# A change to a kernel

A Trainium2 kernel in Tile. Each change is traced through the code before it is run; then its result is given, and at the end why.

## The inputs

From the reference program:

~~~python
kernel_name = 'mk_gnn_preln_d1_gnn_r8_98e71b'
_drawn_inputs = setup_inputs
def setup_inputs(seed: int=0):
    np.random.seed(seed)
    _w = jnp.asarray
    def _rec_inputs():
        import jax
        import jax.numpy as jnp
        _gk = jax.random.key(seed)
        x = -0.0005121 + 1.001 * jax.random.normal(jax.random.fold_in(_gk, 1), (12500, 64), jnp.float32)
        _s = jax.random.randint(jax.random.fold_in(_gk, 2), (100000,), 0, 12500, jnp.int32)
        _d = jax.random.randint(jax.random.fold_in(_gk, 3), (100000,), 0, 12500, jnp.int32)
        _loop = jnp.arange(12500, dtype=jnp.int32)
        src = jnp.concatenate([_s, _d, _loop])
        dst = jnp.concatenate([_d, _s, _loop])
        _o = jnp.argsort(dst, stable=True)
        src = src[_o]
        dst = dst[_o]
        edge_weight1 = jax.random.uniform(jax.random.fold_in(_gk, 12), (212500, 1), jnp.float32, 0.0, 0.999999)
        return (x, src, dst, edge_weight1)
    x, src, dst, edge_weight1 = _rec_inputs()
    def _L0_gnn_setup():
        import jax, jax.numpy as jnp
        import numpy as np
        N_NODES = 6250
        N_EDGES = 100000
        NODE_NF = 64
        HIDDEN_NF = 128
        def _linear_params(key, fan_in, fan_out):
            kw, kb = jax.random.split(key)
            bound = 1.0 / np.sqrt(fan_in)
            W = jax.random.uniform(kw, (fan_in, fan_out), minval=-bound, maxval=bound, dtype=jnp.float32)
            b = jax.random.uniform(kb, (fan_out,), minval=-bound, maxval=bound, dtype=jnp.float32)
            return (W, b)
        key = jax.random.key(seed)
        ks = jax.random.split(key, 8)
        h = jax.random.normal(ks[0], (N_NODES, NODE_NF), dtype=jnp.float32)
        row = jax.random.randint(ks[1], (N_EDGES,), 0, N_NODES)
        col = jax.random.randint(ks[2], (N_EDGES,), 0, N_NODES)
        dist = jax.random.uniform(ks[3], (N_EDGES, 1), dtype=jnp.float32)
        eW1, eb1 = _linear_params(ks[4], 2 * NODE_NF + 1, HIDDEN_NF)
        eW2, eb2 = _linear_params(ks[5], HIDDEN_NF, HIDDEN_NF)
        nW1, nb1 = _linear_params(ks[6], HIDDEN_NF + NODE_NF, HIDDEN_NF)
        nW2, nb2 = _linear_params(ks[7], HIDDEN_NF, NODE_NF)
        return {'h': h, 'row': row, 'col': col, 'dist': dist, 'eW1': eW1, 'eb1': eb1, 'eW2': eW2, 'eb2': eb2, 'nW1': nW1, 'nb1': nb1, 'nW2': nW2, 'nb2': nb2}
    _L0_gnn_all = _L0_gnn_setup()
    _L0_gnn_in = {k: v for k, v in _L0_gnn_all.items() if k in ('eW1', 'eb1', 'eW2', 'eb2', 'nW1', 'nb1', 'nW2', 'nb2')}
    del _L0_gnn_all
    return {'x': x, 'src': src, 'dst': dst, 'edge_weight1': edge_weight1, 'L0_gnn_eW1': _L0_gnn_in['eW1'], 'L0_gnn_eb1': _L0_gnn_in['eb1'], 'L0_gnn_eW2': _L0_gnn_in['eW2'], 'L0_gnn_eb2': _L0_gnn_in['eb2'], 'L0_gnn_nW1': _L0_gnn_in['nW1'], 'L0_gnn_nb1': _L0_gnn_in['nb1'], 'L0_gnn_nW2': _L0_gnn_in['nW2'], 'L0_gnn_nb2': _L0_gnn_in['nb2']}
def setup_inputs(seed=0):
    import zlib
    import numpy as np
    out = dict(_drawn_inputs(seed))
    spreads = {}
    factors = {'edge_weight1': 43.543, 'L0_gnn_eb1': 2.706, 'L0_gnn_nb1': 4.602}
    for name, (base, spread) in spreads.items():
        noise = np.random.default_rng([zlib.crc32(name.encode()), seed]).standard_normal(out[name].shape)
        drawn = base * np.exp(spread * noise) if base else spread * noise
        out[name] = jnp.asarray(drawn.astype(out[name].dtype))
    for name, factor in factors.items():
        out[name] = (out[name] * factor).astype(out[name].dtype)
    return out
~~~

## The kernel

This version passes the check below. Parts that the changes do not touch are left out, as marked.

~~~python
import functools
import itertools
from contextlib import ExitStack
import concourse.bass as bass
import concourse.tile as tile
from concourse import mybir
from concourse._compat import with_exitstack
from concourse.masks import make_identity
F32 = mybir.dt.float32
F16 = mybir.dt.float16
BF16 = mybir.dt.bfloat16
I32 = mybir.dt.int32
# ... lines 13 to 15 left out
PSUM = bass.MemoryType.PSUM
DRAM = bass.MemoryType.DRAM
P = 128
L = 125
# ... lines 20 to 30 left out
G = 4
# ... lines 32 to 35 left out
ENDS = [P * sum(n for n, _, _ in LEVELS[: w + 1]) for w in range(len(LEVELS))]
SURE = [end - spare for end, (_, _, spare) in zip(ENDS, LEVELS)]
# ... lines 38 to 44 left out
def rows_of(ap, parts):
    return bass.AP(tensor=ap.tensor, offset=ap.offset, ap=[[0, parts], [1, ap.shape[-1]]])
@with_exitstack
def tile_gnn(ctx: ExitStack, tc: tile.TileContext, x, src, dst, ew, eW1, eb1, eW2, eb2, nW1, nb1, nW2, nb2, out):
    nc = tc.nc
    N, D = x.shape
    H = eW2.shape[0]
    E = src.shape[0]
    assert D == 64 and H == P and N % L == 0
    NB = N // L
    assert NB % G == 0 and NB <= P
    NP = -(-E // PAIR)
# ... lines 57 to 59 left out
    const = ctx.enter_context(tc.tile_pool(name="const", bufs=1))
    dram = ctx.enter_context(tc.tile_pool(name="dram", bufs=1, space=DRAM))
    q = dram.tile([(NB * CAP + 1) * P, W], F32, name="q")
    zeros = const.tile([ZP, P * G * W // ZP], F32, name="zeros")
    nc.gpsimd.memset(zeros, 0.0)
    quads = q[: NB * ROWS, :].rearrange("(b s) w -> b (s w)", s=G * ROWS)
    fills = [
        (w, B, r)
        for w, (_, _, spare) in enumerate(LEVELS)
        for r in range(SURE[w], ENDS[w], P)
        for B in range(0, NB // G, ZB)
    ]
    ready_at = {w: FILL0 + FILL_EACH * i + FILL_LATE for i, (w, _, _) in enumerate(fills)}
    filled = {w: [] for w in ready_at}
    def fill(w, B, r):
        part = quads[B : B + ZB, r * G * W : min(r + P, ENDS[w]) * G * W].rearrange("b (r n) -> r b n", r=ZP)
        i = nc.scalar.dma_start(part, zeros[:, None, : part.shape[-1]].to_broadcast(list(part.shape))).ins
# ... lines 77 to 79 left out
        filled[w].append(i.name)
    def rows16(dma, to, of):
        for part in (slice(0, 112), slice(112, L)):
# ... lines 83 to 85 left out
    x_rows = x.rearrange("(l b) d -> l b d", b=NB)
# ... lines 87 to 96 left out
    nodes_i = const.tile([P, L], I32, name="nodes_i")
    nc.gpsimd.iota(nodes_i, pattern=[[1, L]], base=1, channel_multiplier=0)
# ... lines 99 to 102 left out
    nodes1 = const.tile([P, L], F32, name="nodes1")
    nc.vector.tensor_copy(nodes1, nodes_i)
    w1 = const.tile([P, 2, H], F32, name="w1")
    w1n = const.tile([P, H], F32, name="w1n")
    for a in range(2):
        half = slice(a * D, (a + 1) * D)
        nc.gpsimd.dma_start(w1[half, :, :], eW1[: 2 * D, :].rearrange("(s k) f -> k s f", s=2))
        nc.gpsimd.dma_start(w1n[half, :], nW1[:D, :])
# ... lines 111 to 113 left out
    nc.gpsimd.dma_start(w1d, rows_of(eW1[2 * D : 2 * D + 1, :], P))
# ... lines 115 to 117 left out
    nc.gpsimd.dma_start(w1g, nW1[D:, :])
    w2n = const.tile([P, D], F32, name="w2n")
# ... lines 120 to 122 left out
    b2r = const.tile([1, G, H], F32, name="b2r")
    nc.gpsimd.dma_start(b2r, bass.AP(tensor=eb2.tensor, offset=eb2.offset, ap=[[0, 1], [0, G], [1, H]]))
    eb2r = b2r[:, 0, :]
    nb2b = const.tile([P, D], F32, name="nb2b")
    nc.gpsimd.dma_start(nb2b, rows_of(nb2, P))
    same = const.tile([P, 1], F32, name="same")
# ... lines 129 to 131 left out
    nc.vector.tensor_scalar(plus, plus, -float(3 * 2**22), None, op0=OP.add)
    nc.vector.scalar_tensor_tensor(same, plus, -32.0, part, op0=OP.mult, op1=OP.add)
    nc.vector.tensor_scalar(plus, same, float(WL + 1), None, op0=OP.is_equal)
    nc.vector.scalar_tensor_tensor(same, plus, -1e6, same, op0=OP.mult, op1=OP.add)
    ones = const.tile([1, P], F32, name="ones")
    nc.vector.memset(ones, 1.0)
    before = const.tile([P, P], BF16, name="before")
    nc.vector.tensor_scalar(before, ahead_i, 0.0, float(G), op0=OP.is_gt, op1=OP.mult)
    rest = const.tile([P, P], BF16, name="rest")
    nc.vector.tensor_scalar(rest, ahead_i, 0.5, float(G), op0=OP.is_lt, op1=OP.mult)
    early = const.tile([P, TB, TB], F32, name="early")
    nc.vector.tensor_scalar(early, early_i, 0.0, float(G), op0=OP.is_gt, op1=OP.mult)
    flag_i = const.tile([1, 1], I32, name="flag_i")
    bad = const.tile([P, 2], F32, name="bad")
    nc.vector.memset(bad, 0.0)
    ta = dram.tile([P * NB, H], F32, name="ta")
    tb = dram.tile([P * NB, H], F32, name="tb")
    dests = dram.tile([NP, NQR, 2, QR], BF16, name="dests")
# ... lines 150 to 156 stand in the diff
                nc.tensor.matmul(ab[:, a, i * H : i * H + H], hr[half, i, :], w1[half, s, :], start=True, stop=True)
        to = to.rearrange("l (i a) h -> l a i h", a=2)
        nc.scalar.copy(to, ab[:, :, : G // 2 * H].rearrange("l a (i h) -> l a i h", h=H))
    hd = dram.tile([P, NB // 2, P], F32, name="hd")
    zd = dram.tile([P, NB // G, 2, G // 2, L], F32, name="zd")
    bkB = const.tile([P, NP, 2 * TB], BF16, name="bkB")
    numbers = const.tile([P, NB, TB], BF16, name="numbers")
    nc.vector.tensor_copy(numbers, nodes1[:, :NB, None].to_broadcast([P, NB, TB]))
    locE = const.tile([P, 2 * TB, NP], F32, name="locE")
    offE = const.tile([P, 2 * TB, NP], F32, name="offE")
    base_i = const.tile([1, NP], I32, name="base_i")
    NW = 3
    wins = [const.tile([P, 2, 2, H], F32, name=f"win{i}") for i in range(NW)]
    for win in wins:
        nc.vector.memset(win, 0.0)
    def extra_rows(dma):
        dma(tb0[:FRONT], zeros[:FRONT, :H])
        for win in wins:
            for i, row in enumerate((eW1[2 * D : 2 * D + 1, :], eb1)):
                of = bass.AP(tensor=row.tensor, offset=row.offset, ap=[[0, 2], [0, 2], [1, H]])
                for a in range(2):
                    dma(win[a * 32 + WL + i :: 64, :, a, :], of)
    out_rows = out.rearrange("(l b) d -> l b d", b=NB)
    def nodes_in(B, sb):
        b = B * G
        xr = sb.tile([L, G, D], F32, name="xr")
        rows16(nc.sync.dma_start, xr, x_rows[:, b : b + G, :])
        nc.gpsimd.tensor_tensor(xr, xr, nb2b[:L, None, :].to_broadcast([L, G, D]), op=OP.add)
# ... lines 185 to 204 stand in the diff
    unsent = []
# ... lines 206 to 215 stand in the diff
        yield
# ... lines 217 to 223 stand in the diff
        os_ = sb.tile([L, G, D], F32, name="os")
        nc.vector.tensor_tensor(os_, o, xr, op=OP.add)
        unsent.append((out_rows[:, b : b + G, :], os_))
    NQ = 4
    ld = ctx.enter_context(tc.tile_pool(name="ld", bufs=2))
    wk = ctx.enter_context(tc.tile_pool(name="wk", bufs=2))
# ... lines 230 to 245 stand in the diff
        mine = cnt.tile([P, NB, TB], F32, name="mine")
        sums = []
        blk, lists = {}, {}
        nblocks = -(-E // BLK)
        needed = [min(w for w, (_, end, _) in enumerate(LEVELS) if s < end) for s in range(nblocks)]
        def load_rows(s):
            if s < nblocks:
                p, g = s // 2, s % 2
                if g == 0:
                    bc = ld.tile([P, 2, QR], BF16, name="bc")
                    lists[p] = [bc, None]
                bc, _ = lists[p]
                if g == 0 or p == 0:
                    m = 1 if p == 0 else 2
                    r = dests[p, 0, g]
                    of = bass.AP(tensor=r.tensor, offset=r.offset, ap=[[2 * QR, NQR], [0, 32], [1, m * QR]])
                    nc.sync.dma_start(bc[:, g : g + m].rearrange("p g e -> p (g e)"), of)
                blk[s] = [bc[:, g]]
        def windows(p):
            table, front, end = (tb, FRONT, NB * P) if 2 * p >= EARLY else (tb0, 0, NE * P)
            if p == 0:
                table, end = tb0[: FRONT + G * P], G * P
            assert 2 * p < EARLY or len(done_b) == NB // G
# ... lines 269 to 299 left out
        def count(s):
            if s < nblocks:
# ... lines 302 to 305 left out
                oh = wk.tile([P, NB, TB], BF16, name="oh")
                nc.vector.tensor_tensor(
                    oh, numbers, buckets[:, None, :].to_broadcast([P, NB, TB]), op=OP.is_equal
                )
                each = wk.tile([P, NB], BF16, name="each")
                with nc.allow_low_precision("whole numbers up to eight"):
                    nc.vector.tensor_reduce(each, oh, AX.X, OP.add)
                if not whole:
                    nc.vector.tensor_scalar(pick, bc, same, plus, op0=OP.is_equal, op1=OP.add)
                elif g == 0:
                    nc.vector.tensor_scalar(lists[p][1], lists[p][0], same, plus, op0=OP.is_equal, op1=OP.add)
# ... lines 317 to 319 left out
            if s > 0:
                nc.tensor.matmul(full, rest, sums.pop(), start=False, stop=True, skip_group_check=True)
            limits = [(SURE[w], OP.is_gt) for w in ready_at if s == ready_at[w]]
            closed = s > 0 and (s == nblocks or needed[s] != needed[s - 1])
            if closed:
                limits.append((SURE[needed[s - 1]], OP.is_lt))
            if s == nblocks:
                limits.append((ROWS, OP.is_gt))
            if limits:
                u = wk.tile([P, NB], F32, name="u")
# ... lines 330 to 339 left out
            sums.append(each)
# ... lines 341 to 349 left out
                pre = wk.tile([P, 2 * TB], F32, name="pre")
                nc.vector.tensor_reduce(pre.rearrange("p (g t) -> p g t", g=2), eq, AX.X, OP.add)
                nc.vector.tensor_tensor(offE[:, :, p], offE[:, :, p], pre, op=OP.add)
            yield
            nc.vector.tensor_tensor(mine, oh, full[:, :, None].to_broadcast([P, NB, TB]), op=OP.mult)
            rank = wk.tile([P, TB], F32, name="rank")
            nc.vector.tensor_reduce(rank, mine.rearrange("p b t -> p t b"), AX.X, OP.add)
            to = top.tile([P, TB], I32, name="to")
            nc.vector.scalar_tensor_tensor(
                to, rank, float(G * ROWS - 1), offE[:, g * TB : (g + 1) * TB, p], op0=OP.min, op1=OP.add
            )
            blk[s].append(to)
            yield
        def send(s):
            p, g = s // 2, s % 2
            assert p in scaled
            _, win, pick, to = blk.pop(s)
            n = min(BLK, E - s * BLK)
# ... lines 368 to 374 stand in the diff
                        at = slice(64 * i, 64 * i + 64)
                        nc.tensor.matmul(
# ... lines 377 to 383 stand in the diff
                ]
# ... lines 385 to 391 stand in the diff
                    nc.scalar.copy(qs[:, ts, :k, H:], at[:, :, :, None].to_broadcast(list(at.shape) + [W - H]))
                for a in range(2):
                    for t in range(2):
                        j = 4 * i + 2 * a + t
                        if j >= nt:
                            continue
                        k = min(P, n - j * P)
                        ins = nc.gpsimd.indirect_dma_start(
                            out=q[:],
                            out_offset=bass.IndirectOffsetOnAxis(ap=to[:k, j : j + 1], axis=0),
                            in_=qs[:k, t, a, :],
                            in_offset=None,
                        ).ins
                        tc.declare_no_dep(ins, group="rows", reason="each edge has a row of its own")
                        tc.declare_no_dep(ins, group="loads", reason="loaded ranks were full before")
                        for w in filled:
                            if s < ready_at[w]:
                                tc.declare_no_dep(ins, group=f"fills{w}", reason="ranks before the empty slots")
# ... lines 410 to 416 left out
        def send_all(s0, s1):
            for s in range(s0, s1):
# ... lines 419 to 422 left out
                for j, _ in enumerate(itertools.zip_longest(send(s), count(s + 1))):
                    pending[needed[s]] -= j == PIECES - 1
                    yield
        batches = [(w, B, n) for w, (n, _, _) in enumerate(LEVELS) for B in range(NB // G)]
        flat = [(w, B, n) for w, B, n in batches for _ in range(n)]
        steps = [list(dict.fromkeys(flat[i : i + 2])) for i in range(0, len(flat), 2)]
        assert all(sum(n for _, _, n in s) == 2 for s in steps)
        U = 2 * G
        PIECES = 1 + TB // G
        pending = [needed.count(w) for w in range(len(LEVELS))]
        batch, st = {}, {}
        def fetch(k):
            if k >= len(steps):
                return
            qt = ld2.tile([P, U, W], F32, name="qt")
            for c, same in itertools.groupby(steps[k], lambda x: x[0]):
                same = list(same)
                _, B, n = same[0]
                i, m = steps[k].index(same[0]), len(same)
                at = q[B * G * ROWS + G * (ENDS[c] - n * P), :]
# ... lines 443 to 447 left out
                for later in range(c + 1, len(LEVELS)):
                    tc.declare_no_dep(ins, group=f"rows{later}", reason="these ranks were full before")
# ... lines 450 to 452 left out
            st[k] = {"qt": qt}
        def s_a(k):
            st[k]["a"] = [rows_of_a(c, B) for c, B, _ in steps[k]]
        def rows_of_a(c, B):
            while B not in done_a:
                next(feed)
            if c == len(LEVELS) - 1 and not ndp:
                kept.clear()
                keeping.close()
                holding.close()
                for name, bufs in (("nd_in", 8), ("nd", 2), ("al", 6)):
                    ndp.append(work.enter_context(tc.tile_pool(name=name, bufs=bufs, side="right")))
            a = kept.get(B)
            if a is None:
                if lap and not ndp and B <= LAST_KEPT:
                    a = kept[B] = lap[0].tile([P, G, H], F32, name=f"al{B}")
                elif ndp:
                    a = ndp[2].tile([P, G, H], F32, name="a_last")
                else:
                    a = ld2.tile([P, G, H], F32, name="a", bufs=NQ)
                nc.sync.dma_start(a, ta_buckets[:, B * G : B * G + G])
            return a
        def of(k):
            n = steps[k][0][2]
            return st[k]["qt"], st[k]["a"], [(u % n * G + u // n, u // n) for u in range(U)]
# ... lines 478 to 484 stand in the diff
            st[k]["lr"] = lr
        def s_one_t(k):
            oneT = sw.tile([L, U, P], F32, name="oneT")
            nc.vector.tensor_scalar(oneT, st[k].pop("lr")[:L], part1[:L, :], None, op0=OP.is_equal)
            st[k]["oneT"] = oneT
# ... lines 490 to 496 stand in the diff
                    skip_group_check=True,
                )
            for b, same in itertools.groupby(range(U), lambda u: tiles[u][1]):
                same = list(same)
                cols = slice(same[0], same[-1] + 1)
                nc.tensor.matmul(
                    pt[:, cols, :], a[b // G][:L, b % G, :], oneT[:, cols, :], start=False, stop=True,
                    skip_group_check=True,
                )
            e1 = sw.tile([P, U, P], F32, name="e1")
            nc.scalar.activation(e1, pt, AF.Silu)
            st[k]["e1"] = e1
        def s_one(k):
            qt, _, _ = of(k)
            n = steps[k][0][2]
            wide = [P, U // n, n, L]
            loc = qt[:, :, H : H + 1].rearrange("p (j b) w -> p b j w", j=n)
            one = sw.tile([P, U, L], F32, name="one")
            nc.vector.tensor_tensor(
                one.rearrange("p (b j) l -> p b j l", j=n),
                nodes1[:, None, None, :].to_broadcast(wide),
                loc.to_broadcast(wide),
                op=OP.is_equal,
            )
            st[k]["one"] = one
            fetch(k + NQ)
            for c, B, _ in steps[k]:
# ... lines 524 to 537 stand in the diff
                )
            e2 = sw.tile([P, U, H], F32, name="e2")
            nc.scalar.activation(e2, p2, AF.Silu)
# ... lines 541 to 552 stand in the diff
            if half < n - 1:
# ... lines 554 to 560 stand in the diff
                nc.vector.tensor_tensor(v, v, seg, op=OP.add)
            if c == len(LEVELS) - 1:
                tails.append(B)
            if half == 1:
                st.pop(k)
        def tick():
            for t in list(going):
                t[1] += 1
                if next(t[0], 0) == 0:
# ... lines 570 to 582 stand in the diff
            xs = xs[:, :n, :]
            wide = [P, n, D]
            mean = fp.tile([P, NE], F32, name="mean")[:, :n]
            nc.vector.tensor_reduce(mean, xs, AX.X, OP.add)
            nc.vector.tensor_scalar(mean, mean, 1.0 / D, None, op0=OP.mult)
            cen = fp1.tile([P, NE, D], F32, name="cen")[:, :n]
            nc.vector.tensor_tensor(cen, xs, mean[:, :, None].to_broadcast(wide), op=OP.subtract)
            if early:
                nc.vector.tensor_tensor(xs, cen, cen, op=OP.mult)
            else:
                nc.scalar.activation(xs, cen, AF.Square)
            yield
            var = fp.tile([P, NE], F32, name="var")[:, :n]
            nc.vector.tensor_reduce(var, xs, AX.X, OP.add)
            nc.vector.tensor_scalar(var, var, 1.0 / D, EPS, op0=OP.mult, op1=OP.add)
            nc.scalar.activation(var, var, AF.Sqrt)
            yield
            nc.vector.reciprocal(var, var)
# ... lines 601 to 607 stand in the diff
                )
            hr = fp.tile([P, G // 2, P], F32, name="hr")
            nc.scalar.copy(hr, ht)
            return hr
        def first_rows(g):
# ... lines 613 to 619 stand in the diff
        def loaded(b0, n, xs):
            for part_ in (slice(0, 112), slice(112, L)):
                nc.sync.dma_start(xs[part_, :n, :], x_rows[part_, b0 : b0 + n, :])
            yield
        def normed(b0, n, xs):
            yield from norm(xs, n)
            yield
            ready.add(b0)
        def products(b0, g, xs):
            assert b0 in ready
            b = b0 + g
            hr = turned(xs, g)
            yield
            if b // G in FIRST_KEPT:
# ... lines 634 to 646 stand in the diff
            yield
        def turns(todo, width):
            todo, doing = [x if type(x) is tuple else (None, x) for x in todo], []
            while todo or doing:
                if todo and len(doing) < width and (todo[0][0] is None or todo[0][0] in ready):
                    doing.append(todo.pop(0)[1])
                for d in list(doing):
                    if next(d, 0) == 0:
                        doing.remove(d)
                    else:
                        yield
        def destinations():
            far = lp.tile([NP, 1], F32, name="far")
            nc.vector.tensor_scalar(far, part[:NP], NP - 1.5, float(BEYOND), op0=OP.is_gt, op1=OP.mult)
            lim = lp.tile([NP, 1], F32, name="lim")
            nc.vector.tensor_scalar(lim, part[:NP], EARLY / 2 - 0.5, float((NB - NE) * P), op0=OP.is_gt, op1=OP.mult)
            nc.vector.tensor_scalar(lim, lim, float(NE * P - SPAN), None, op0=OP.add)
            low = lp.tile([NP, 1], F32, name="low")
            nc.vector.tensor_scalar(low, part[:NP], EARLY / 2 - 0.5, -float(FRONT), op0=OP.is_lt, op1=OP.mult)
            few = lp.tile([NP, 1], F32, name="few")
            nc.vector.tensor_scalar(few, part[:NP], 0.5, -float((NE - G) * P), op0=OP.is_lt, op1=OP.mult)
            nc.vector.tensor_tensor(lim, lim, few, op=OP.add)
            yield
            nc.scalar.copy(f, dstR)
            assert -(-LAST // QR) == 2 * NQR - 1
            nc.vector.tensor_scalar(fv[:, 2 * NQR - 1, :], fv[:, 2 * NQR - 1, :], far, None, op0=OP.add)
            base = lp.tile([NP, 1], F32, name="base")
            nc.vector.tensor_tensor(lo, fv[:, :, 0], steps15[:NP], op=OP.subtract)
            nc.vector.tensor_reduce(base, lo, AX.X, OP.min)
            nc.vector.tensor_scalar(base, base, lim, low, op0=OP.min, op1=OP.max)
            nc.vector.tensor_scalar(lo, steps15[:NP], base, None, op0=OP.add)
            for g in range(2):
                nc.vector.tensor_tensor(
                    rowsD[:, :, g, :],
                    fv[:, NQR * g : NQR * (g + 1), :],
                    lo[:, NQR * g : NQR * (g + 1), None].to_broadcast([NP, NQR, QR]),
                    op=OP.subtract,
                )
# ... lines 685 to 697 stand in the diff
                yield
        def sources(p0, p1):
            v, loc = srcE[:, :, p0:p1], locE[:, :, p0:p1]
            nc.vector.tensor_scalar(loc, v, 0.5 - NB / 2 - (NB + 1), 1.0 / NB, op0=OP.add, op1=OP.mult)
            nc.vector.tensor_scalar(loc, loc, float(3 * 2**22), None, op0=OP.add)
            nc.vector.tensor_scalar(loc, loc, -float(3 * 2**22), None, op0=OP.add)
            yield
            nc.vector.tensor_scalar(loc, loc, 1.0, None, op0=OP.add)
            nc.vector.scalar_tensor_tensor(bkE[:, :, p0:p1], loc, -float(NB), v, op0=OP.mult, op1=OP.add)
            if p1 < NP:
                nc.vector.tensor_copy(bkB[:, p0:p1, :], bkE[:, :, p0:p1].rearrange("p t k -> p k t"))
            yield
            if p1 == NP:
                end = (nblocks - 1) % 2 * TB
                nt, k = divmod(E - (nblocks - 1) * BLK, P)
                over = lp.tile([P, 1], F32, name="over")
                nc.vector.tensor_scalar(over, part, k - 0.5, 1000.0, op0=OP.is_gt, op1=OP.mult)
# ... lines 715 to 728 left out
        def checks():
            ends = lp.tile([NP, 2, 2 * NQR], F32, name="ends")
            for i, (op, sign, limit) in enumerate(((OP.max, 1.0, WL - 0.5), (OP.min, -1.0, 0.5))):
# ... lines 732 to 737 left out
        def groups():
            starts = list(range(0, NB, CH))
            size = lambda b0: min(CH, NB - b0)
            of = [(b0, size(b0), xss[i % len(xss)]) for i, b0 in enumerate(starts)]
            todo = [loaded(*of[0]), loaded(*of[1]), normed(*of[0])]
            for i, b0 in enumerate(starts):
                if i + 2 < len(starts):
                    todo.append((b0, loaded(*of[i + 2])))
# ... lines 746 to 751 left out
        qsp = holding.enter_context(tc.tile_pool(name="qs", bufs=8, side="right"))
        eap = holding.enter_context(tc.tile_pool(name="ea", bufs=1, side="right"))
        feeding = ExitStack()
        fp = feeding.enter_context(tc.tile_pool(name="fp", bufs=3, side="right"))
        fp1 = feeding.enter_context(tc.tile_pool(name="fp1", bufs=1, side="right"))
        xss = [fp1.tile([P, CH, D], F32, name=f"xs{i}") for i in range(3)]
        for xs in xss:
            nc.gpsimd.memset(xs, 0.0)
        with tc.tile_pool(name="lists", bufs=1, side="right") as lp:
            x0 = lp.tile([P, NE, D], F32, name="x0")
# ... lines 762 to 782 left out
            nc.scalar.activation(root, ones[:, :1], AF.Sqrt)
# ... lines 784 to 787 left out
            next(near)
            next(places)
            list(near)
            next(table)
            next(places)
            nc.scalar.copy(sf[:, :BLK], srcR[:, :BLK])
            list(table)
            nc.scalar.copy(sf[:, BLK:], srcR[:, BLK:])
            list(places)
            load_rows(0)
            load_rows(1)
            next(far)
            list(by_edges())
            list(sources(0, FIRST))
            list(scale(0, FIRST))
            load(0)
            counting = count(0)
            next(counting)
            todo = groups()
            list(counting)
            load(1)
            for _ in range(2):
                list(todo.pop(0))
            sending = send_all(0, 2 * FIRST)
            feed = itertools.chain(far, *(first_rows(g) for g in range(G, NE, G)))
            for _ in range(2 * PIECES):
                next(sending)
                for _ in range(2):
# ... lines 816 to 822 stand in the diff
                    next(feed, None)
# ... lines 824 to 833 stand in the diff
        pieces = send_all(2 * FIRST, nblocks)
        LEAD = 3 * PIECES
        total = PIECES * (nblocks - 2 * FIRST)
        goal_of = lambda w: min(PIECES * (LEVELS[w][1] - 2 * FIRST) + LEAD, total)
        for done in range(1, goal_of(0) + 1):
            next(pieces)
            for _ in range(3):
                next(feed, None)
        for i in range(NQ):
            fetch(i)
        first = -3
        marks = [(0, goal_of(0))]
        for w in range(1, len(LEVELS)):
            by = sum(n for _, _, n in batches[: w * (NB // G)]) // 2 - NQ - 0.5
            marks.append((hooks * (by - first), goal_of(w)))
        at = 0
        for k in range(first, len(steps) + 2):
            for s in turn:
                if s is None:
                    while len(marks) > 1 and at >= marks[1][0]:
                        marks.pop(0)
                    if len(marks) > 1:
                        (t0, n0), (t1, n1) = marks[:2]
                        goal = n0 + (n1 - n0) * (at + 1 - t0) / (t1 - t0)
                        while done + 1 <= goal + 0.001:
                            next(pieces, None)
                            done += 1
                    at += 1
                    for _ in range(2):
                        if not lap and next(feed, 0) == 0:
                            feeding.close()
                            lap.append(keeping.enter_context(tc.tile_pool(name="la", bufs=1, side="right")))
                    tick()
                else:
                    f, ahead = s
                    if 0 <= k + ahead < len(steps):
# ... lines 870 to 876 stand in the diff
                m = cnt.tile([1, 1], F32, name="m")
                nc.vector.tensor_reduce(m, fp, AX.X, OP.max)
                nc.vector.tensor_copy(flag_i, m)
        while tails or going:
            tick()
        send_out()
# ... lines 883 to 891 stand in the diff
    nc = tc.nc
    NR = -(-(N + P) // P)
    ET = E // P
    with ExitStack() as ctx:
        gd = ctx.enter_context(tc.tile_pool(name="gd", bufs=1, space=DRAM))
        gc = ctx.enter_context(tc.tile_pool(name="gc", bufs=1))
        gw = ctx.enter_context(tc.tile_pool(name="gw", bufs=1))
        gp = ctx.enter_context(tc.tile_pool(name="gp", bufs=1, space=PSUM))
        sums = gd.tile([NR * P, H], F32, name="sums")
        zero = gc.tile([P, H], F32, name="zero")
        nc.vector.memset(zero, 0.0)
        nc.sync.dma_start(
            sums.rearrange("(p r) d -> p r d", r=NR), zero[:, None, :].to_broadcast([P, NR, H])
        )
        diff = gc.tile([P, P], I32, name="diff")
        nc.gpsimd.iota(diff, pattern=[[1, P]], base=0, channel_multiplier=-1)
        before = gc.tile([P, P], F32, name="before")
        nc.vector.tensor_scalar(before, diff, 0.0, None, op0=OP.is_lt)
        spare = gc.tile([P, 1], F32, name="spare")
        nc.vector.tensor_scalar(spare, part, float(N), None, op0=OP.add)
        def tile_of(at, n):
# ... lines 913 to 922 left out
            for k, (idx, table) in enumerate(((si, ta[:]), (di, tb[:]))):
                got = gw.tile([P, H], F32, name=f"got{k}")
                nc.gpsimd.indirect_dma_start(
                    out=got[:n],
# ... lines 927 to 930 left out
                nc.vector.tensor_tensor(pre[:n], pre[:n], got[:n], op=OP.add)
# ... lines 932 to 935 left out
            same = gw.tile([P, P], F32, name="same")
            nc.vector.tensor_tensor(same[:n, :n], srow[:n, :n], sf[:n].to_broadcast([n, n]), op=OP.is_equal)
            scr = gw.tile([P, P], F32, name="scr")
            nc.vector.tensor_tensor(scr[:n, :n], same[:n, :n], before[:n, :n], op=OP.mult)
# ... lines 940 to 946 left out
            pt = gp.tile([P, P], F32, name="gpt")
            nc.tensor.transpose(pt[:, :n], pre[:n], ident[:n, :n])
            e1 = gw.tile([P, P], F32, name="ge1")
            nc.scalar.activation(e1[:, :n], pt[:, :n], AF.Silu)
            p2 = gp.tile([P, H], F32, name="gp2")
            nc.tensor.matmul(p2[:n], ones[:, :n], eb2r, start=True, stop=False)
            nc.tensor.matmul(p2[:n], e1[:, :n], w2, start=False, stop=True)
            e2 = gw.tile([P, H], F32, name="ge2")
            nc.scalar.activation(e2[:n], p2[:n], AF.Silu)
            ps = gp.tile([P, H], F32, name="gps")
            nc.tensor.matmul(ps[:n], same[:n, :n], e2[:n], start=True, stop=True)
            add = gw.tile([P, H], F32, name="gadd")
            nc.scalar.copy(add[:n], ps[:n])
# ... lines 960 to 970 left out
        for b in range(NB):
            sb = gw.tile([L, H], F32, name="sb")
            nc.sync.dma_start(sb, sums[: NB * L, :].rearrange("(l b) d -> l b d", b=NB)[:, b, :])
            tp = gp.tile([P, L], F32, name="tp")
            nc.tensor.transpose(tp, sb, ident[:L, :L])
            nc.scalar.copy(aggT[:, b, :], tp)
# ... lines 977 to 981 left out
def kernel(**inputs):
# ... lines 983 to 989 left out
    for name in _INS:
        a = _np.ascontiguousarray(inputs[name])
        arrays[f"in_{name}_dram"] = a
        args.append(nc.dram_tensor(f"in_{name}_dram", a.shape, _mybir.dt.from_np(a.dtype), kind="ExternalInput").ap())
    for i, (shape, dtype) in enumerate(_OUTS):
        dt = _mybir.dt.from_np(_np.dtype(dtype))
        args.append(nc.dram_tensor(f"out_{i}_dram", shape, dt, kind="ExternalOutput").ap())
# ... lines 997 to 1000 left out
~~~

## The check

Each version is built for the chip and then run in the instruction-level simulator with its race detector on. The run must end, and the outputs must be finite and agree with the reference within bounds. A version can fail by a data race, a semaphore race, a deadlock, NaN or inf, wrong values, a read of memory that it has not written, or a refusal by the build. The simulator fills memory that was never written with NaN and refuses most reads of bytes that still belong to an earlier tile. Tile gives a tile its slot at its first write; tiles of one tag take their slots in the order in which the code first writes them, while other ready work may be reordered; a deadlock over slots is found when the kernel is built.

## Change 1, to the kernel above

~~~diff
--- before.py
+++ after.py
@@ -150,7 +150,7 @@
     tb0 = dram.tile([FRONT + P * NE, H], F32, name="tb0")
     ta_buckets, tb_buckets = (t.rearrange("(l b) f -> l b f", b=NB) for t in (ta, tb))
     def product(s, hr, ps, to):
-        ab = ps.tile([P, 2, 4 * H], F32, name="ab", tag="pt")
+        ab = ps.rearrange("p (a u) h -> p a (u h)", a=2)
         for a in range(2):
             half = slice(a * D, (a + 1) * D)
             for i in range(G // 2):
@@ -185,20 +185,19 @@
         zh = sb.tile([P, 2, G // 2, L], F32, name="zh")
         nc.sync.dma_start(zh, zd[:, B])
         return xr, zh
-    def node_part(B, ps, sb, tag):
+    def node_part(B, sb):
         b = B * G
         hr = sb.tile([P, G // 2, P], F32, name="hrn", tag="hr")
         nc.sync.dma_start(hr, hd[:, b // 2 : b // 2 + G // 2, :])
         for _ in range(6):
             yield
-        z = [ps.tile([P, G // 2, L], F32, name="zp", tag=tag) for _ in range(2)]
+        z = bank(2, G // 2, L)
         for a in range(2):
             half = slice(a * D, (a + 1) * D)
-            nc.tensor.matmul(z[a], w1n[half, :], hr[half, :, :L], start=True, stop=True)
+            nc.tensor.matmul(z[:, a], w1n[half, :], hr[half, :, :L], start=True, stop=True)
         zh = sb.tile([P, G, H], F32, name="zn", tag="got")
         zh = zh.rearrange("p b h -> p (b h)")[:, : G * L].rearrange("p (a i l) -> p a i l", a=2, l=L)
-        for a in range(2):
-            nc.scalar.copy(zh[:, a], z[a])
+        nc.scalar.copy(zh, z)
         yield
         nc.sync.dma_start(zd[:, B], zh)
         yield
@@ -206,10 +205,10 @@
     def send_out():
         while unsent:
             rows16(nc.sync.dma_start, *unsent.pop(0))
-    def nodes(B, xr, zh, ps, sb, tag, zb=None):
+    def nodes(B, xr, zh, z_of, o_of, sb):
         b = B * G
         zs = sb.tile([P, 2, G // 2, L], F32, name="zs", bufs=3)
-        z = zb if zb is not None else ps.tile([P, 2, G // 2, L], F32, name="z", tag=tag)
+        z = z_of()
         for a in range(2):
             nc.tensor.matmul(z[:, a], w1g, aggT[:, b + a : b + G : 2, :], start=True, stop=True)
         send_out()
@@ -217,7 +216,7 @@
         nc.vector.tensor_tensor(zs, z, zh, op=OP.add)
         nc.scalar.activation(zs, zs, AF.Silu, bias=nb1c)
         yield
-        o = ps.tile([L, G, D], F32, name="o", tag=tag)
+        o = o_of()
         for t in range(G):
             nc.tensor.matmul(o[:, t, :], zs[:, t % 2, t // 2, :], w2n, start=True, stop=True)
         yield
@@ -230,16 +229,22 @@
     cnt = ctx.enter_context(tc.tile_pool(name="cnt", bufs=1))
     top = ctx.enter_context(tc.tile_pool(name="to", bufs=4))
     with ExitStack() as work:
-        mm = work.enter_context(tc.tile_pool(name="mm", bufs=2, space=PSUM))
-        ptp = work.enter_context(tc.tile_pool(name="pt", bufs=1, space=PSUM))
-        p2p = work.enter_context(tc.tile_pool(name="p2", bufs=1, space=PSUM))
-        sgp = work.enter_context(tc.tile_pool(name="sg", bufs=1, space=PSUM))
+        psum = work.enter_context(tc.tile_pool(name="psum", bufs=1, space=PSUM))
+        pt = psum.tile([P, 2 * G, P], F32, name="pt")
+        p2 = psum.tile([P, 2 * G, H], F32, name="p2")
+        seg = psum.tile([P, 4 * P], F32, name="seg")[:, : G * L].rearrange("p (b l) -> p b l", l=L)
+        free = itertools.cycle([psum.tile([P, 4 * P], F32, name=f"bank{i}") for i in range(2)])
+        def bank(*shape):
+            v = next(free)[:, : shape[-1] * shape[-2] * (shape[0] if len(shape) == 3 else 1)]
+            if len(shape) == 3:
+                return v.rearrange("p (a b c) -> p a b c", a=shape[0], b=shape[1])
+            return v.rearrange("p (a b) -> p a b", a=shape[0])
         work.enter_context(
             tc.manual_schedule(
                 engines={mybir.EngineType.PE, mybir.EngineType.DVE, mybir.EngineType.Activation, mybir.EngineType.SP}
             )
         )
-        cb = sgp.tile([P, 4 * P], F32, name="counts")
+        cb = psum.tile([P, 4 * P], F32, name="counts")
         full, zb = cb[:, :NB], cb[:, : G * L].rearrange("p (a i l) -> p a i l", a=2, l=L)
         nc.tensor.matmul(full, before, identb[:, :NB], start=True, stop=True)
         nc.vector.memset(full, -1.0)
@@ -368,7 +373,7 @@
             nt = -(-n // P)
             yield
             halves = [[sum(4 * i + 2 * a + t < nt for a in range(2)) for t in range(2)] for i in range(2)]
-            qps = [mm.tile([P, 2, 2, H], F32, name="qp", tag="mm") for _ in range(2)]
+            qps = [bank(2, 2, H) for _ in range(2)]
             for t in range(2):
                 for i, n_of in enumerate(halves):
                     if n_of[t]:
@@ -377,7 +382,7 @@
                             qps[i][:, t, : n_of[t]], pick[at, t * P : (t + 1) * P], win[at, : n_of[t]], start=True, stop=True
                         )
             parts = []
-            for i, qp in enumerate(qps):
+            for i, qp in reversed(list(enumerate(qps))):
                 qs = qsp.tile([P, 2, 2, W], F32, name="qs")
                 same = [(slice(0, 2), 2)] if halves[i] == [2, 2] else [
                     (slice(t, t + 1), k) for t, k in enumerate(halves[i]) if k
@@ -385,7 +390,7 @@
                 for ts, k in same:
                     nc.scalar.copy(qs[:, ts, :k, :H], qp[:, ts, :k, :])
                 parts.append((i, same, qs))
-            for i, same, qs in parts:
+            for i, same, qs in parts[::-1]:
                 places = locE[:, g * TB : (g + 1) * TB, p].rearrange("p (i a t) -> p i t a", a=2, i=2)
                 for ts, k in same:
                     at = places[:, i, ts, :k]
@@ -478,7 +483,7 @@
         def s_lr(k):
             qt, _, tiles = of(k)
             loc = qt.rearrange("p j w -> p (j w)").bitcast(BF16)
-            lr = mm.tile([P, U, P], BF16, name="lr", tag="mm")
+            lr = bank(1, 4 * P)[:, 0].bitcast(BF16).rearrange("p (u e) -> p u e", u=U)
             for u, (j, _) in enumerate(tiles):
                 at = 2 * (j * W + H) + 1
                 nc.tensor.transpose(lr[:L, u, :], loc[:, at : at + 1].to_broadcast([P, L]), identb)
@@ -490,7 +495,6 @@
         def s_pt(k):
             qt, a, tiles = of(k)
             oneT = st[k].pop("oneT")
-            pt = ptp.tile([P, U, P], F32, name="pt")
             for u, (j, _) in enumerate(tiles):
                 nc.tensor.matmul(
                     pt[:, u, :], qt[:, j, :H], ident, is_transpose=True, start=u % G == 0, stop=False,
@@ -524,14 +528,12 @@
                 if c == len(LEVELS) - 1:
                     node_in[B] = nodes_in(B, ndp[0])
         def s_bias(k):
-            p2 = p2p.tile([P, U, H], F32, name="p2")
             nc.scalar.copy(
                 p2.rearrange("p (i g) h -> p i (g h)", i=2),
                 b2f.rearrange("p g h -> p (g h)")[:, None, :].to_broadcast([P, 2, G * H]),
             )
-            st[k]["p2"] = p2
         def s_p2(k):
-            e1, p2 = st[k].pop("e1"), st[k].pop("p2")
+            e1 = st[k].pop("e1")
             for u in range(U):
                 nc.tensor.matmul(
                     p2[:, u, :], e1[:, u, :], w2, start=False, stop=u % G == G - 1, skip_group_check=True
@@ -541,12 +543,10 @@
             st[k]["e2"] = e2
         def s_seg(half, k):
             e2, one, n = st[k]["e2"], st[k]["one"], steps[k][0][2]
-            if half == 0 or n == 1:
-                st[k]["seg"] = sgp.tile([P, G, L], F32, name="seg")
             for u in range(half * G, half * G + G):
                 b, j = u // n % G, u % n
                 nc.tensor.matmul(
-                    st[k]["seg"][:, b, :], e2[:, u, :], one[:, u, :], start=j == 0, stop=j == n - 1
+                    seg[:, b, :], e2[:, u, :], one[:, u, :], start=j == 0, stop=j == n - 1
                 )
         def s_add(half, k):
             n = steps[k][0][2]
@@ -554,7 +554,6 @@
                 return
             c, B, _ = steps[k][half if n == 1 else 0]
             v = aggT[:, B * G : B * G + G, :]
-            seg = st[k].pop("seg")
             if c == 0:
                 nc.vector.tensor_copy(v, seg)
             else:
@@ -570,13 +569,13 @@
                     going.remove(t)
             if tails and all(i > 2 for _, i in going):
                 B = tails.pop(0)
-                going.append([nodes(B, *node_in.pop(B), mm, ndp[1], "mm", zb), 1])
+                going.append([nodes(B, *node_in.pop(B), lambda: zb, lambda: bank(1, G, D)[:L, 0], ndp[1]), 1])
                 next(going[-1][0])
         tails, going, node_in = [], [], {}
-        add, seg = (lambda half: functools.partial(s_add, half)), (lambda half: functools.partial(s_seg, half))
         turn = [
-            (s_pt, 1), (s_a, 3), (s_one_t, 2), (add(1), -2), (s_one, 0), None, None, (s_p2, 0), (s_bias, 1), None,
-            (seg(0), -1), None, (add(0), -1), None, (seg(1), -1), None, (s_lr, 3),
+            (s_pt, 1), (s_a, 3), (s_one_t, 2), (functools.partial(s_add, 1), -2), (s_one, 0), None, None, (s_p2, 0), (s_bias, 1), None,
+            (functools.partial(s_seg, 0), -1), None, (functools.partial(s_add, 0), -1), None,
+            (functools.partial(s_seg, 1), -1), None, (s_lr, 3),
         ]
         hooks = sum(1 for s in turn if s is None)
         def norm(xs, n, early=False):
@@ -601,7 +600,7 @@
             nc.vector.scalar_tensor_tensor(xs, cen, 0.0, var[:, :, None].to_broadcast(wide), op0=OP.max, op1=OP.mult)
             yield
         def turned(xs, g):
-            ht = mm.tile([P, G // 2, P], F32, name="ht", tag="mm")
+            ht = bank(G // 2, P)
             for i in range(G // 2):
                 nc.tensor.transpose(
                     ht[:, i, :], xs[:, g + 2 * i : g + 2 * i + 2, :].rearrange("p j d -> p (j d)"), ident
@@ -613,7 +612,7 @@
             hr = turned(x0, g)
             yield
             got = fp.tile([P, G, H], F32, name="got")
-            product(1, hr, ptp, got)
+            product(1, hr, pt, got)
             yield
             nc.scalar.dma_start(tb0[FRONT:].rearrange("(j p) f -> p j f", p=P)[:, g : g + G, :], got)
             yield
@@ -634,13 +633,13 @@
                 rows_a = kept[b // G] = eap.tile([P, G, H], F32, name=f"ae{b // G}")
             else:
                 rows_a = fp.tile([P, G, H], F32, name="rows_a")
-            product(0, hr, ptp, rows_a)
+            product(0, hr, pt, rows_a)
             nc.sync.dma_start(hd[:, b // 2 : (b + G) // 2, :], hr)
             yield
             nc.sync.dma_start(ta_buckets[:, b : b + G, :], rows_a)
             done_a.append(b // G)
             got = fp.tile([P, G, H], F32, name="got")
-            product(1, hr, ptp, got)
+            product(1, hr, pt, got)
             yield
             nc.sync.dma_start(tb_buckets[:, b : b + G, :], got)
             done_b.append(b // G)
@@ -685,13 +684,13 @@
             nc.vector.tensor_scalar(base, base, float(FRONT), None, op0=OP.add)
             nc.sync.dma_start(dests, rowsD)
             yield
-            lot = mm.tile([1, NP], F32, name="lot", tag="mm")
+            lot = bank(1, NP)[:1, 0]
             nc.tensor.transpose(lot, base, ident[:NP, :NP])
             nc.scalar.copy(base_i, lot)
             yield
         def by_edges():
             for k0 in range(0, 2 * TB, 4):
-                tr = mm.tile([P, 4, NP], F32, name="tr", tag="mm")
+                tr = bank(4, NP)
                 for k in range(4):
                     nc.tensor.transpose(tr[:, k, :], sf[:, (k0 + k) * P : (k0 + k + 1) * P], ident[:NP, :NP])
                 nc.scalar.add(srcE[:, k0 : k0 + 4, :], tr, float(NB + 1))
@@ -816,7 +815,7 @@
                     next(feed, None)
             list(feed)
             windows(1)
-            later = turns([node_part(B, mm, fp, "mm") for B in range(NB // G)], 3)
+            later = turns([node_part(B, fp) for B in range(NB // G)], 3)
             feed = itertools.chain(sources(FIRST, NP), scale(FIRST, NP), checks(), turns(todo, 3), later)
             for _ in sending:
                 for _ in range(4):
@@ -824,10 +823,9 @@
         aggp = ctx.enter_context(tc.tile_pool(name="aggp", bufs=1))
         aggT = aggp.tile([P, NB, L], F32, name="aggT")
         b2f = aggp.tile([P, G, H], F32, name="b2f")
-        p2 = p2p.tile([P, 2, G, H], F32, name="p2")
         for i in range(2):
-            nc.tensor.matmul(p2[:, i], ones, b2r, start=True, stop=True)
-        nc.scalar.copy(b2f, p2[:, 0])
+            nc.tensor.matmul(p2[:, i * G : i * G + G], ones, b2r, start=True, stop=True)
+        nc.scalar.copy(b2f, p2[:, :G])
         sw = work.enter_context(tc.tile_pool(name="sw", bufs=2))
         ld2 = work.enter_context(tc.tile_pool(name="ld2", bufs=NQ))
         ndp, lap = [], []
@@ -870,7 +868,7 @@
                         f(k + ahead)
             if k == len(steps) - 4:
                 assert done == total
-                fp = mm.tile([1, P], F32, name="fp", tag="mm")
+                fp = bank(1, P)[:1, 0]
                 s = cnt.tile([P, 1], F32, name="s")
                 nc.vector.tensor_tensor(s, bad[:, 0:1], bad[:, 1:2], op=OP.add)
                 nc.tensor.transpose(fp, s, ident)
@@ -883,9 +881,10 @@
     flag = nc.values_load(flag_i[0:1, 0:1], min_val=0, max_val=1000)
     with tc.If(flag > 0):
         general_sums(tc, N, E, NB, H, src, dst, ew, ta, tb, aggT, w1d, eb1b, w2, ident, ones, eb2r, part)
-        with tc.tile_pool(name="fin", bufs=2) as fin, tc.tile_pool(name="fps", bufs=4, space=PSUM) as fps:
+        with tc.tile_pool(name="fin", bufs=2) as fin, tc.tile_pool(name="fps", bufs=2, space=PSUM) as fps:
             for B in range(NB // G):
-                for _ in nodes(B, *nodes_in(B, fin), fps, fin, "fps"):
+                z, o = fps.tile([P, 2, G // 2, L], F32, name="z"), fps.tile([L, G, D], F32, name="o")
+                for _ in nodes(B, *nodes_in(B, fin), lambda: z, lambda: o, fin):
                     pass
             send_out()
 def general_sums(tc, N, E, NB, H, src, dst, ew, ta, tb, aggT, w1d, eb1b, w2, ident, ones, eb2r, part):
~~~

### Trace

1. Hunks in order.
- `product`: `ab` becomes a view of the persistent `pt`.
- `node_part`: `z` is one `bank(2, 2, 125)` instead of two `mm` tiles, with one copy instead of two.
- `nodes`: `z` and `o` come from callables.
- Pools: one PSUM pool with `pt`, `p2`, `seg`, `bank0`, `bank1`, `counts`; `bank()` cycles over two fixed tiles.
- `send`: `qps` from `bank`; `qs` copies in reversed order, `parts[::-1]` afterwards.
- `s_lr`: `lr` from `bank`, bitcast to BF16.
- `s_pt`, `s_bias`, `s_p2`, `s_seg`, `s_add`: persistent `pt`, `p2`, `seg`.
- `tick`: `o` from `bank`; `turn` is rewritten with the same order.
- `turned`, `lot`, `tr`, `fp`: from `bank`.
- `b2f` setup: slices of the persistent `p2`.
- Fallback branch: `fps` with tags `z` and `o`, `bufs=2`.

2. PSUM space. `pt` is 8×128×4 = 4096 B, 2 banks; `p2` is 2 banks; `seg`, `bank0`, `bank1` and `counts` are 1 bank each. The total is 16384 B, 8 banks, exactly the limit. The fallback needs `z` at 2000 B and `o` at 1024 B, one bank each, times 2, so 4 banks, after `work` and `general_sums` have closed. Space fits.

3. Views. `bank(2, 2, H)` is 512 columns, `bank(2, 2, 125)` is 500, and `bank(1, G, D)` is 256. `bank(4, NP)` held one `mm` slot before; PAIR, on which NP rests, is left out. `ab` gives `a` = 0 the first bank of `pt` and `a` = 1 the second, as the old `[P, 2, 4*H]` tile did. The BF16 view of `lr` is 1024 elements = 8×128; each transpose output has unit step, even length 128 and a 256-byte-aligned start.

4. What the cycle removes. With tag `mm`, a third tile could not be written before an earlier tile was released by its readers. Now a bank is one tile, and a read depends on whichever write was traced last before it. Every value held across another `bank()` call has to be checked.

5. Short holders. `turned` writes `ht` and copies it with `nc.scalar.copy(hr, ht)` with no yield between. `lot` and `node_part`'s `z` are the same. `qps` takes both banks, and both are copied to `qs` before the scatters; a few lines there are left out. These close on their adjacent reads.

6. Is `lr` overwritten before its read? `(s_lr, 3)` is the last entry of turn k and writes `lr` for step k+3. `(s_one_t, 2)` in turn k+1 reads it, after `(s_pt, 1)` and `(s_a, 3)`. No hook lies between them. `rows_of_a` runs `next(feed)` only while `B not in done_a`, and each `turned` call takes one bank: the first takes the other bank, a second would take the bank of `lr`. With the old two-slot tag, a second `ht` would have taken the slot of the first, which is copied out by then, and left `lr` alone. How far `feed` has advanced depends on `LEVELS`, which is left out, so this stays open as a minor risk.

7. Is `o` overwritten before its read? `o = o_of()` is written in the `tick` of one hook, then `yield`; `nc.vector.tensor_tensor(os_, o, xr)` is traced in the next hook's `tick`. That next hook first runs `next(pieces)` and two `next(feed)`. One piece of `send` takes both banks, which would overwrite `o`. Tails start only at `c == len(LEVELS) - 1`. `goal_of(w)` is capped at `total`, and the last mark falls before the last level begins, so pieces are finished by then if the last goal reaches `total`; `assert done == total` near the end requires that, since no pieces advance once one mark is left. `rows_of_a` also uses `keeping.close()` and `holding.close()` at the last level, which close `qsp`, so sending and feeding are over. What remains in that phase is `lr` once per turn, `o` once per `B`, and `fp`.

8. `lr` against `o` in the last level. If `o` is taken in the seventh hook of turn k (bank X), `s_lr` takes Y, `s_one_t` reads Y, and the first hook of k+1 reads X. No clash. If `lr` is taken first, it is read before any hook. A new `nodes` starts only when all running ones have `i > 2`, so a second `o` comes two ticks later, after the first is read. At `k == len(steps) - 4`, `s_lr` writes step len−1, then `fp` takes the next bank. If an `o` was taken in the seventh hook of that turn, the sequence is `o` X, `lr` Y, `fp` X, and `fp` overwrites partition 0 of `o`. Tick timing: tails are appended in `add(1)` before hook 1 and `add(0)` after hook 4. A start in hook 1 writes `z`, hook 2 traces `zs` (`i` = 2), hook 3 writes `o` (`i` = 3) and admits the next start, hook 4 reads `o`. A tail from `add(0)` starts in hook 5, gives `o` in hook 7 and is read in hook 1 of the next turn.

9. Does that case arise? `add(0)` appends a tail only when `half < n - 1` is false, so n = 1 at the last level. A last level with a spare and one 128-row batch is consistent with `steps` pairing two batches and with the `n == 1` branches, but `LEVELS` is left out. With n = 1, turn len−4 runs `add(0)` for step len−5, a last-level step: start in hook 5, `o` in hook 7 on X, `lr` on Y, `fp` on X. The old code then had three `mm` tiles for two slots: `fp` waited for a release of `o` or `lr`. The flag reduce `tensor_reduce(m, fp)` sits on DVE, traced before both `s_one_t` and the `os_` add, and DVE is under `manual_schedule`. That would have been a slot deadlock in the passing code, so the hook count needs a second look: hook 1 start (from `add(1)`) gives `o` in hook 3, hook 5 start gives `o` in hook 7. Either n = 2 at the last level, where only `add(1)` appends and `o` falls in hook 3, or the old build would not have passed. The passing build excludes the three-live case.

10. Alternation. Two slots allowed any free slot; the cycle forces alternation. A long-held `o` on X with two short tiles in between would have been legal before and now lands the second on X. In the last level only `lr` and `fp` are candidates, and `lr` is still live when `fp` comes, which step 9 covers. For `lr` with two `turned` calls in `s_a`, `feed` has run three steps per piece for the whole first goal, so `done_a` is probably complete.

11. `node_part` row tiles. `z[:, 0]` and `z[:, 1]` now share one bank, columns 0–249 and 250–499. The matmuls use `w1n[0:64]`, `hr[0:64]` and `w1n[64:128]`, `hr[64:128]`: K = 64, row tiles at 0 and 64, both writing all 128 partitions, issued back to back. The old code gave each its own tile. The Trainium skill, "PSUM — Partial Sum Buffer", states that different row tiles may not access one bank at once, that software must synchronise them, and that two such writes raise a collision. Tile gives two TensorE instructions queue order only, so no wait is placed between them. This occurs for every B from 0 to 24.

12. Other row-tile pairs. `qps[i]` with `at = 64*i` still uses two different banks, and `ab` does too. `p2` keeps its written-bits from the two `start=True` setup matmuls, one per bank, and `seg` is read by `s_add` before its next writer.

13. Forecast. The conflict in step 11 is structural and is met as soon as `later` runs, ahead of the possible overwrites in steps 6 and 10. A PSUM bank conflict between the two `node_part` matmuls is expected.

Verdict before the run: it fails with a data race (chance of passing: 10 in 100).

### Result

The version failed with a data race.

~~~text
PsumBankConflict: PSUM bank conflict (core 0): PE WRITE(bank0_161) and the earlier PE WRITE(bank0_161) both use PSUM bank 5, partitions 0-31, and nothing orders them: the earlier instruction is PE instruction #450 and engine PE is only synchronized with PE instructions through #445. PSUM collision: two Tensor Engine matmuls from different row tiles (stationary operands at SBUF partitions 0 and 64, tiling mode 64x128) write the same PSUM bank quadrant (partitions 0-127 and 0-127) without ordering. The PE array runs different row tiles of one tiling mode concurrently; on trn2 this is NRT error 1004 (PSUM_COLLISION) at 4 or more fp32 columns per matmul and silently wrong sums at 1-2 columns.
Prior Instruction I-2106 :  PE Matmult wait:S[Activation_49]>=188 out=[dt.float32@bank0_161_set:[[512, 128], [1, 250]]] in=[dt.float32@hrn_1999_set:[[256, 64], [128, 2], [1, 125]], dt.float32@w1n_85_set:[[128, 64], [1, 128]]] start_tensor_calc=True stop_tensor_calc=True tile_size=(64, 128) tile_position=(0, 0)  update:S[PE_49]++1
Current Instruction I-2107 :  PE Matmult wait:S[DMASW3_49]>=16 out=[dt.float32@bank0_161_set+250:[[512, 128], [1, 250]]] in=[dt.float32@hrn_1999_set+16384:[[256, 64], [128, 2], [1, 125]], dt.float32@w1n_85_set+8192:[[128, 64], [1, 128]]] start_tensor_calc=True stop_tensor_calc=True tile_size=(64, 128) tile_position=(64, 0)  update:S[PE_49]++1
~~~

## Trying a fix

Step 11 found it: I-2106 (row tile 0, columns 0-249) and I-2107 (row tile 64, offset 250) are the two `node_part` matmuls into `z = bank(2, G // 2, L)`, both in `bank0_161`. Each half needs its own bank, as `qps` has, with one copy per half.

~~~diff
--- before.py
+++ after.py
@@ -192,11 +192,12 @@
         for _ in range(6):
             yield
-        z = bank(2, G // 2, L)
+        z = [bank(G // 2, L) for _ in range(2)]
         for a in range(2):
             half = slice(a * D, (a + 1) * D)
-            nc.tensor.matmul(z[:, a], w1n[half, :], hr[half, :, :L], start=True, stop=True)
+            nc.tensor.matmul(z[a], w1n[half, :], hr[half, :, :L], start=True, stop=True)
         zh = sb.tile([P, G, H], F32, name="zn", tag="got")
         zh = zh.rearrange("p b h -> p (b h)")[:, : G * L].rearrange("p (a i l) -> p a i l", a=2, l=L)
-        nc.scalar.copy(zh, z)
+        for a in range(2):
+            nc.scalar.copy(zh[:, a], z[a])
         yield
         nc.sync.dma_start(zd[:, B], zh)
~~~

Two successive `bank` calls give `bank0` and `bank1`, so the row tiles write different banks. Both are read before the next yield, and later writers wait for those reads. No PSUM is added: the total stays at eight banks. The remaining risk is that `node_part` now takes both banks, which would overwrite an `lr` if `rows_of_a` still advanced `feed`. The assertion on `done_b` in `windows` makes that unlikely. Chance of passing: 87 in 100.

The patched version passed the check.

The run confirms that the two row tiles of `node_part` no longer conflict and that no other fault is detected; it was not run on a chip. The patch cures the fault and puts no wait between the two matmuls; the second one now waits for the last readers of its own bank instead. It gives up the shared bank and the single `nc.scalar.copy(zh, z)`, while keeping the rest of the change. No other printed place writes one bank from two row tiles unordered. The forecast's risk to `lr` did not show, and `node_part` could not have caused it: in the printed `feed`, `later` comes after `turns(todo, 3)`, and `done_a` grows only in `products`, so once a `node_part` runs, `rows_of_a` finds its `B` in `done_a` and does not call `next(feed)`. The forecast's use of the assertion in `windows` rested on `EARLY`, which is left out.

## Why change 1 failed

The rule is in the Trainium skill, "PSUM — Partial Sum Buffer": different row tiles may not access one bank at the same time, and software must order them; disjoint columns do not help. Before the change, the two `zp` tiles, both live under tag `mm`, kept the matmuls in separate banks. By the same page a chip would be harmed too, with error 1004 at this width (not run on a chip).

The trace in hindsight. Step 11 decided it, and it holds. Steps 8 and 9 miscount the hooks: `turn` holds six `None` entries, so there is no seventh hook. A tail from `add(0)` that starts in hook 5 writes `o` in hook 1 of the next turn, after `s_one_t` has read `lr` and after `fp` has been read, and `o` is read in hook 2. The clash of `o`, `lr` and `fp` in step 9 therefore does not arise for n = 1 either, and its choice between n = 2 and a failing old build was not needed.

Steps 3 (NP), 6, 7 and 9 rested on left-out lines, chiefly `LEVELS`, and step 10's "probably complete" was a guess. The patched version keeps the `bank()` holders questioned in steps 6 to 10. Its pass shows no overwrite of `lr` or `o` that the check detects, though `node_part` now takes two banks per call instead of one, which shifts the alternation. What the failing version would have done past the conflict was not run.

To carry over. When PSUM tiles are merged or repacked into one bank, check the operand start partitions of every matmul writing that bank: matmuls from different row tiles of one tiling mode (here partitions 0 and 64) that write the same 32-partition quadrant need separate banks or a synchronised order between them, even at disjoint columns.
